# A change to a kernel

A Trainium2 kernel in raw Bass. Each change is traced through the code before it is run; then its result is given, and at the end why.

## The inputs

The reference program's inputs, by name, type and shape:

~~~text
x: float32 [32, 256, 64]
adj: float32 [256, 256]
L0_gnn_weight: float32 [320, 64]
L0_gnn_bias: float32 [64]
L1_gnn_Wh: float32 [8, 64, 128]
L1_gnn_bh: float32 [8, 128]
L1_gnn_W_out: float32 [1024, 64]
L1_gnn_b_out: float32 [64]
~~~

## The kernel

This version passes the check below. Parts that the changes do not touch are left out, as marked.

~~~python
import concourse.bass as bass
from concourse import mybir
from contextlib import ExitStack
P = 128
NEG_INF = 1e16
SLOPE = 0.01
EPS = 1e-5
MIX = "mix"
SLOTS = [0, 1, 2, 3, 4, 5, MIX, 6, 7]
LAG = dict(y=0, y_hi=0, y_lo=0, scores=0, values=1, weighted=1, mask=1, masked=2, shifted=1, transposed=2,
           exp=2, applied=3, reciprocal=3, normalised=3, part_hi=4, part_lo=3, back=4, back_sb=5,
           projected=5, biased=5, leaky=6, out_hi=6, out_lo=5, out=6)
def graph_block(nc, x, adj, l0_w, l0_b, wh, bh, w_out, b_out, out):
    F32 = mybir.dt.float32
    F32R = mybir.dt.float32r
    ALU = mybir.AluOpType
    ACT = mybir.ActivationFunctionType
    AX = mybir.AxisListType
    B, N, K = x.shape
    HEADS, _, D = wh.shape
    T = N // P
    NM = l0_w.shape[0] // K
    CB = 8
    CHUNKS = B // CB
    PAIRS = CB // 2
    BK = CB * K
    ctx = ExitStack()
    with ctx:
        def sb(name, shape, dt=F32):
            return ctx.enter_context(nc.sbuf_tensor(name, shape, dt))
        def sem(name):
            return ctx.enter_context(nc.semaphore(name))
        bank = [ctx.enter_context(nc.psum_tensor(f"bank{i}", [P, 512], F32)) for i in range(8)]
        ident = sb("ident", [P, P])
# ... lines 35 to 42 left out
        head_wt = sb("head_wt", [D, HEADS, 2, K])
        head_b_rows = sb("head_b_rows", [HEADS, D])
        head_b = sb("head_b", [D, HEADS])
        head_hi = sb("head_hi", [P, HEADS, D], F32R)
        head_lo = sb("head_lo", [P, HEADS, D], F32R)
        gram = sb("gram", [P, HEADS, P], F32R)
        out_w = sb("out_w", [P, HEADS, K])
        out_parts = sb("out_parts", [P, HEADS, 2, K], F32R)
        out_b = sb("out_b", [P, K])
# ... lines 52 to 76 left out
        pz = sb("pz", [P, 3, T, K])
        y = sb("y", [P, 2, N], F32R)
        pz_parts = sb("pz_parts", [P, 2, T, 2, K], F32R)
        pzt = sb("pzt", [P, 2, N], F32R)
        cat_raw = sb("cat_raw", [D, 2, N])
        cat = sb("cat", [D, 2, N])
        cat_hi = sb("cat_hi", [D, 2, N], F32R)
        cat_lo = sb("cat_lo", [D, 2, N], F32R)
        m_parts = sb("m_parts", [K, 2, N])
        m_ht = sb("m_ht", [K, N])
        m_hv = sb("m_hv", [P, T, K + 1])
        m_o = sb("m_o", [P, T, K])
        m_l = sb("m_l", [P, T, K])
        Y, HV, SC, ST, AV, CT, WO, ZT = bank
# ... lines 91 to 115 left out
        s_wt_sb = sem("head_weights_t_in_sbuf")
        s_w_hi = sem("head_weights_high")
        s_w_lo = sem("head_weights_low")
        s_gram = sem("gram_done")
        s_gram_hi = sem("gram_high")
        s_gram_lo = sem("gram_low")
# ... lines 122 to 128 left out
        a_av = sem("applied")
        a_rs = sem("reciprocal")
        a_pz = sem("normalised")
        h_y = sem("head_y_done")
        h_y_hi = sem("head_y_high")
        h_y_lo = sem("head_y_low")
        h_pz_hi = sem("head_normalised_high")
        h_pz_lo = sem("head_normalised_low")
        h_zt = sem("head_normalised_transposed")
        h_zt_sb = sem("head_normalised_t_in_sbuf")
        h_ct = sem("head_projected")
        h_cat = sem("head_projected_with_bias")
        h_lk = sem("head_leaky")
        h_cat_hi = sem("head_leaky_high")
        h_cat_lo = sem("head_leaky_low")
        h_wo = sem("head_projected_out")
        m_read = sem("mix_projection_read_out")
        m_ht_sb = sem("mix_ht_in_sbuf")
        m_tr = sem("mix_values_transposed")
        m_hv_sb = sem("mix_values_in_sbuf")
        m_bias = sem("mix_output_with_bias")
# ... lines 150 to 152 left out
        s_apart = sem("apart")
        MIX_AT = SLOTS.index(MIX)
        class Slot:
# ... lines 156 to 169 left out
            def at_or_later(self, n):
                return type(self.g) is not int or self.n >= n
            def after(self, heads):
                return type(self.g) is not int or self.heads > heads
            def head_before(self, k):
                at = self.at
                while k:
                    at -= 1
                    if SLOTS[at] != MIX:
                        k -= 1
                return slot_at(self.r, at)
        def slot_at(b, at):
            while at < 0:
                at += len(SLOTS)
                b = b - 1
            return Slot(b, at)
        def at_stage(b, p, stage):
            s = slot_at(b, p - LAG[stage])
            return s if s.exists else None
        def head_at(b, p, stage):
            s = at_stage(b, p, stage)
            return None if s is None or s.is_mix else s
        def mix_at(b, p, stage):
            s = at_stage(b, p, stage)
            return s if s is not None and s.is_mix else None
        def last_in_tile(b, p, stage):
            for back in (3, 6):
                s = slot_at(b, p - LAG[stage] - back)
                if s.exists:
                    return s
        def rounds(engine, body):
            body(0)
            body(1)
            with nc.Fori(2, B, engines=[engine]) as b:
                body(b)
            body(B)
            body(B + 1)
        def apart(eng):
            eng.sem_inc(s_apart, 1)
        block = ctx.enter_context(nc.Block())
        @block.sync
        def _(sp):
            xv = x.rearrange("b (p t) k -> p b (t k)", t=T)
            xd = xs[:, :, :, :].rearrange("p b t k -> p b (t k)")
            sp.dma_start(adj_raw[:, :, :], adj.rearrange("(p t) m -> p t m", t=T)).then_inc(s_ld_adj, 16)
            for c in range(CHUNKS):
                sp.dma_start(xd[:, c * CB:(c + 1) * CB, :], xv[:, c * CB:(c + 1) * CB, :]).then_inc(s_ld_x[c], 16)
            ov = out.rearrange("b (p t) k -> p b (t k)", t=T)
            def store(g):
                sp.wait_ge(m_y, g + 1)
                sp.dma_start(ov[:, bass.ds(g, 1), :], xd[:, bass.ds(g, 1), :]).then_inc(s_out, 16)
            with nc.Fori(0, B, engines=[mybir.EngineType.SP]) as g:
                store(g)
            sp.wait_ge(s_out, 16 * B)
        @block.gpsimd
        def _(pool):
# ... lines 226 to 251 left out
            def shift(b, p):
                s = at_stage(b, p, "shifted")
                if s is None:
                    return
                pool.wait_ge(a_nv, s.n)
                apart(pool)
                for t in range(T):
                    here = nv[:, s.at % 3, t, :]
                    last = pool.tensor_scalar(here, here, -1.0, nmax[:, s.at % 3, t:t + 1], ALU.mult, ALU.add)
                last.then_inc(a_dd, 1)
            def product_low(b, p):
                s = at_stage(b, p, "part_lo")
                if s is None:
                    return
                if s.is_mix:
                    pool.wait_ge(a_pz, s.n)
                    apart(pool)
                    pool.tensor_tensor(m_o[:, :, :], pz[:, s.at % 3, :, :],
                                       out_b[:, :].unsqueeze(1).broadcast_to([P, T, K]), ALU.add).then_inc(m_bias, 1)
                    return
                pool.wait_ge(h_pz_hi, s.heads)
                apart(pool)
                pool.tensor_tensor(pz_parts[:, s.kind % 2, :, 1, :], pz[:, s.at % 3, :, :],
                                   pz_parts[:, s.kind % 2, :, 0, :].bitcast(F32), ALU.subtract).then_inc(h_pz_lo, 1)
            def out_low(b, p):
                s = at_stage(b, p, "out_lo")
                if s is None:
                    return
                if s.is_mix:
                    pool.wait_ge(m_lk, s.mixes)
                    apart(pool)
                    here = xs[:, bass.ds(s.g, 1), :, :].rearrange("p b t k -> p (b t) k")
                    pool.tensor_tensor(here, m_l[:, :, :], here, ALU.add).then_inc(m_y, 1)
                    return
                pool.wait_ge(h_cat_hi, s.heads)
                if s.after(2):
                    pool.wait_ge(h_wo, s.heads - 2)
                apart(pool)
                pool.tensor_tensor(cat_lo[:, s.kind % 2, :], cat[:, s.kind % 2, :],
                                   cat_hi[:, s.kind % 2, :].bitcast(F32), ALU.subtract).then_inc(h_cat_lo, 1)
            def attend(b):
                for p in range(len(SLOTS)):
                    shift(b, p)
                    product_low(b, p)
                    out_low(b, p)
            rounds(mybir.EngineType.Pool, attend)
        @block.scalar
        def _(act):
            def ln_act(n):
                act.wait_ge(s_ln, 4 * n + 2)
                act.activation(sq[:, :, :, :], hn[:, n % 2, :, :, :], ACT.Square).then_inc(s_ln_sq, 1)
                act.wait_ge(s_ln, 4 * n + 3)
                act.activation(ln_std[:, :], ln_var[:, :], ACT.Sqrt, scale=1.0 / K, bias=eps[:, :]).then_inc(s_ln_std, 1)
            def adj_copy():
                act.wait_ge(s_adj_tp, 1)
                act.activation(adj_t[:, :, :].rearrange("p t n -> p (t n)"), bank[0][:, :], ACT.Copy).then_inc(s_adj_t, 1)
# ... lines 308 to 324 left out
            for c in range(CHUNKS):
                conv_act(c)
                if c + 2 < CHUNKS:
                    ln_act(c + 2)
            act.activation(head_hi[:, :, :], head_w[:, :, :], ACT.Copy).then_inc(s_w_hi, 1)
            act.activation(out_parts[:, :, 0, :], out_w[:, :, :], ACT.Copy).then_inc(s_w_hi, 1)
            act.wait_ge(s_wt, 1)
            for r in range(2):
                act.activation(head_wt[:, :, r, :], bank[0][:, :].rearrange("d (h k) -> d h k", h=HEADS),
                               ACT.Copy).then_inc(s_wt_sb, 1)
            act.activation(head_b[:, :], bank[1][:, 0:HEADS], ACT.Copy).then_inc(s_wt_sb, 1)
            for i in range(2):
                act.wait_ge(s_gram, i + 1)
                act.activation(gram[:, 4 * i:4 * i + 4, :].rearrange("p h k -> p (h k)"), bank[2 + i][:, :],
                               ACT.Copy).then_inc(s_gram_hi, 1)
            def doubled(c):
                act.wait_ge(s_hn, CHUNKS + T * (c + 1))
                if c >= 2:
                    act.wait_ge(s_xt, PAIRS * (c - 1))
                zc = z[:, c * CB:(c + 1) * CB, :, 0:K].rearrange("p b t k -> p t b k")
                for r in range(2):
                    act.activation(z_two[c % 2][:, :, :, r, :], zc, ACT.Copy).then_inc(s_two, 1)
# ... lines 347 to 350 left out
            for i in range(B // 2):
                act.wait_ge(s_xt, i + 1)
                act.activation(zt_hi[:, 2 * i:2 * i + 2, :].rearrange("k b n -> k (b n)"), bank[i % 2][:, :],
                               ACT.Copy).then_inc(s_xt_hi, 1)
                if i % PAIRS == PAIRS - 1 and i // PAIRS + 2 < CHUNKS:
                    ln_act(CHUNKS + i // PAIRS + 2)
                    doubled(i // PAIRS + 2)
            def y_high(b, p):
                s = at_stage(b, p, "y_hi")
                if s is None:
                    return
                if s.is_mix:
                    act.wait_ge(h_wo, (s.g + 1) * HEADS)
                    for r in range(2):
                        last = act.activation(m_parts[:, r, :], WO[r * K:(r + 1) * K, 0:N], ACT.Copy)
                    last.then_inc(m_read, 1)
                    return
                act.wait_ge(h_y, s.heads)
                if s.after(2):
                    act.wait_ge(a_sc, s.head_before(2).n)
                act.activation(y[:, s.kind % 2, :], Y[:, 0:N], ACT.Copy).then_inc(h_y_hi, 1)
            def values(b, p):
                s = mix_at(b, p, "values")
                if s is not None:
                    act.wait_ge(m_tr, s.mixes)
                    act.activation(m_hv[:, :, 0:K], HV[:, 0:T * K].rearrange("p (t k) -> p t k", t=T),
                                   ACT.Copy).then_inc(m_hv_sb, 1)
            def exponentials(b, p):
                s = at_stage(b, p, "exp")
                if s is None:
                    return
                act.wait_ge(a_st, s.n)
                before = last_in_tile(b, p, "exp")
                if before is not None:
                    act.wait_ge(a_av, before.n)
                act.activation(pt[:, s.at % 3, :, :].rearrange("p t n -> p (t n)"), ST[:, :], ACT.Exp).then_inc(a_pt, 1)
            def normalise(b, p):
                s = at_stage(b, p, "normalised")
                if s is None:
                    return
                act.wait_ge(a_rs, s.n)
                before = last_in_tile(b, p, "normalised")
                if before is not None:
                    act.wait_ge(m_bias if before.is_mix else h_pz_lo, before.mixes if before.is_mix else before.heads)
                for t in range(T):
                    last = act.activation(pz[:, s.at % 3, t, :], AV[:, t * (K + 1):t * (K + 1) + K], ACT.Copy,
                                          scale=rs[:, s.at % 3, t:t + 1])
                last.then_inc(a_pz, 1)
            def product_high(b, p):
                s = head_at(b, p, "part_hi")
                if s is None:
                    return
                act.wait_ge(a_pz, s.n)
                if s.after(2):
                    act.wait_ge(h_zt, s.heads - 2)
                act.activation(pz_parts[:, s.kind % 2, :, 0, :], pz[:, s.at % 3, :, :], ACT.Copy).then_inc(h_pz_hi, 1)
            def back_to_sbuf(b, p):
                s = head_at(b, p, "back_sb")
                if s is None:
                    return
                act.wait_ge(h_zt, s.heads)
                if s.after(2):
                    act.wait_ge(h_ct, s.heads - 2)
                act.activation(pzt[:, s.kind % 2, :], ZT[:, 0:N], ACT.Copy).then_inc(h_zt_sb, 1)
            def add_bias(b, p):
                s = head_at(b, p, "biased")
                if s is None:
                    return
                act.wait_ge(h_ct, s.heads)
                if s.after(2):
                    act.wait_ge(h_lk, s.heads - 2)
                act.activation(cat_raw[:, s.kind % 2, :], CT[:, 0:N], ACT.Identity, bias=head_b[:, s.kind:s.kind + 1])\
                   .then_inc(h_cat, 1)
            def out_high(b, p):
                s = head_at(b, p, "out_hi")
                if s is None:
                    return
                act.wait_ge(h_lk, s.heads)
                if s.after(2):
                    act.wait_ge(h_wo, s.heads - 2)
                act.activation(cat_hi[:, s.kind % 2, :], cat[:, s.kind % 2, :], ACT.Copy).then_inc(h_cat_hi, 1)
            def attend(b):
                for p in range(len(SLOTS)):
                    back_to_sbuf(b, p)
                    values(b, p)
                    product_high(b, p)
                    y_high(b, p)
                    out_high(b, p)
                    normalise(b, p)
                    exponentials(b, p)
                    add_bias(b, p)
            rounds(mybir.EngineType.Activation, attend)
        @block.vector
        def _(dve):
# ... lines 445 to 462 left out
                def wide(a):
                    return a[:, :].unsqueeze(2).broadcast_to([P, CB * T, K])
# ... lines 465 to 482 left out
            def first_norm(c):
                dve.wait_ge(s_ld_x[c], 16)
                if c >= 2:
                    dve.wait_ge(s_pt, 2 * (c - 1))
                layernorm(c, c)
            first_norm(0)
            first_norm(1)
            for c in range(CHUNKS):
                for t in range(T):
                    dve.wait_ge(s_cm, 3 * T * c + 2 * T + t + 1)
                    dve.wait_ge(s_xb, c + 1)
                    dve.tensor_tensor(xs[:, c * CB:(c + 1) * CB, t, :],
                                      bank[6 + t][:, :].rearrange("p (b k) -> p b k", b=CB),
                                      xb[:, c % 2, :, t, :], ALU.add).then_inc(s_x1, 1)
                if c + 2 < CHUNKS:
                    first_norm(c + 2)
            dve.wait_ge(s_w_hi, 2)
            dve.tensor_tensor(head_lo[:, :, :], head_w[:, :, :], head_hi[:, :, :].bitcast(F32), ALU.subtract).then_inc(s_w_lo, 1)
            dve.tensor_tensor(out_parts[:, :, 1, :], out_w[:, :, :], out_parts[:, :, 0, :].bitcast(F32), ALU.subtract).then_inc(s_w_lo, 1)
            for i in range(2):
                dve.wait_ge(s_gram_hi, i + 1)
                part = gram[K:P, 4 * i:4 * i + 4, :].rearrange("p h k -> p (h k)")
                dve.tensor_tensor(part, bank[2 + i][K:P, :], part.bitcast(F32), ALU.subtract).then_inc(s_gram_lo, 1)
            def low_parts(c):
                for i in range(c * PAIRS, (c + 1) * PAIRS):
                    dve.wait_ge(s_xt_hi, i + 1)
                    dve.tensor_tensor(zt_lo[:, 2 * i:2 * i + 2, :].rearrange("k b n -> k (b n)"), bank[i % 2][:, :],
                                      zt_hi[:, 2 * i:2 * i + 2, :].bitcast(F32).rearrange("k b n -> k (b n)"),
                                      ALU.subtract).then_inc(s_xt_lo, 1)
# ... lines 512 to 517 left out
            def weigh(b, p):
                s = at_stage(b, p, "weighted")
                if s is not None:
                    dve.wait_ge(a_sc, s.n)
                    dve.tensor_tensor(u[:, s.at % 3, :, :].rearrange("p t n -> p (t n)"), SC[:, :],
                                      neg_adj[:, :, :].rearrange("p t n -> p (t n)"), ALU.mult).then_inc(a_u, 1)
            def mask(b, p):
                s = at_stage(b, p, "mask")
                if s is not None:
                    dve.wait_ge(a_u, s.n)
                    if s.at_or_later(2):
                        dve.wait_ge(a_nv, s.n - 1)
                    dve.tensor_scalar(msk[:, :, :].rearrange("p t n -> p (t n)"),
                                      u[:, s.at % 3, :, :].rearrange("p t n -> p (t n)"), 0.0, NEG_INF,
                                      ALU.is_equal, ALU.mult).then_inc(a_msk, 1)
            def masked(b, p):
                s = at_stage(b, p, "masked")
                if s is None:
                    return
                dve.wait_ge(a_msk, s.n)
                before = last_in_tile(b, p, "masked")
                if before is not None:
                    dve.wait_ge(a_st, before.n)
                apart(dve)
                for t in range(T):
                    last = dve.tensor_tensor_reduce(nv[:, s.at % 3, t, :], msk[:, t, :], u[:, s.at % 3, t, :], 1.0, 3e38,
                                                    ALU.add, ALU.min, nmax[:, s.at % 3, t:t + 1])
                last.then_inc(a_nv, 1)
            def y_low(b, p):
                s = at_stage(b, p, "y_lo")
                if s is None:
                    return
                if s.is_mix:
                    dve.wait_ge(m_read, s.mixes)
                    dve.tensor_tensor(m_ht[:, :], m_parts[:, 0, :], m_parts[:, 1, :], ALU.add).then_inc(m_ht_sb, 1)
                    return
                dve.wait_ge(h_y_hi, s.heads)
                low = y[K:P, s.kind % 2, :]
                dve.tensor_tensor(low, Y[K:P, 0:N], low.bitcast(F32), ALU.subtract).then_inc(h_y_lo, 1)
            def reciprocal(b, p):
                s = at_stage(b, p, "reciprocal")
                if s is None:
                    return
                dve.wait_ge(a_av, s.n)
                before = last_in_tile(b, p, "reciprocal")
                if before is not None:
                    dve.wait_ge(a_pz, before.n)
                dve.reciprocal(rs[:, s.at % 3, :], AV[:, K:T * (K + 1):K + 1]).then_inc(a_rs, 1)
            def leaky(b, p):
                s = at_stage(b, p, "leaky")
                if s is None:
                    return
                if s.is_mix:
                    dve.wait_ge(m_bias, s.mixes)
                    dve.scalar_tensor_tensor(m_l[:, :, :], m_o[:, :, :], SLOPE, m_o[:, :, :],
                                             ALU.mult, ALU.max).then_inc(m_lk, 1)
                    return
                dve.wait_ge(h_cat, s.heads)
                if s.after(2):
                    dve.wait_ge(h_cat_lo, s.heads - 2)
                dve.scalar_tensor_tensor(cat[:, s.kind % 2, :], cat_raw[:, s.kind % 2, :], SLOPE,
                                         cat_raw[:, s.kind % 2, :], ALU.mult, ALU.max).then_inc(h_lk, 1)
            def attend(b):
                for p in range(len(SLOTS)):
                    masked(b, p)
                    weigh(b, p)
                    leaky(b, p)
                    mask(b, p)
                    reciprocal(b, p)
                    y_low(b, p)
            rounds(mybir.EngineType.DVE, attend)
        @block.tensor
        def _(pe):
# ... lines 591 to 634 left out
            for h in range(HEADS):
                pe.transpose(bank[0][:, h * K:(h + 1) * K], head_w[0:K, h, :], ident[0:K, 0:K])
            pe.transpose(bank[1][:, 0:HEADS], head_b_rows[:, :], ident[0:HEADS, 0:HEADS]).then_inc(s_wt, 1)
            pe.wait_ge(s_wt_sb, 3)
            for i in range(2):
                for h in range(4 * i, 4 * i + 4):
                    two = head_wt[:, h, :, :].rearrange("d r k -> d (r k)")
                    last = pe.matmul(bank[2 + i][:, (h % 4) * P:(h % 4 + 1) * P], two, two, start=True, stop=True)
                last.then_inc(s_gram, 1)
# ... lines 644 to 655 left out
            pe.wait_ge(s_gram_lo, 2)
            pe.wait_ge(s_w_lo, 2)
            pe.wait_ge(s_negadj, 1)
            def weights_y(b, p):
                s = head_at(b, p, "y")
                if s is None:
                    return
                if s.after(1):
                    pe.wait_ge(h_y_lo, s.heads - 1)
                for i, part in enumerate((zt_hi, zt_lo)):
                    last = pe.matmul(Y[:, 0:N], gram[:, s.kind, :], part[:, bass.ds(s.g, 1), :].rearrange("k b n -> k (b n)"),
                                     start=(i == 0), stop=(i == 1))
                last.then_inc(h_y, 1)
            def scores(b, p):
                s = at_stage(b, p, "scores")
                if s is None:
                    return
                pe.wait_ge(m_ht_sb if s.is_mix else h_y_lo, s.mixes if s.is_mix else s.heads)
                if s.at_or_later(2):
                    pe.wait_ge(a_u, s.n - 1)
                if s.is_mix:
                    apart(pe)
                    for t in range(T):
                        last = pe.matmul(SC[:, t * N:(t + 1) * N], m_ht[:, t * P:(t + 1) * P], m_ht[:, :],
                                         start=True, stop=True)
                    last.then_inc(a_sc, 1)
                    for t in range(T):
                        last = pe.transpose(HV[:, t * K:(t + 1) * K], m_ht[:, t * P:(t + 1) * P], ident[0:K, 0:K])
                    last.then_inc(m_tr, 1)
                    return
                for t in range(T):
                    for i, part in enumerate((zt_hi, zt_lo)):
                        last = pe.matmul(SC[:, t * N:(t + 1) * N], y[:, s.kind % 2, t * P:(t + 1) * P],
                                         part[:, bass.ds(s.g, 1), :].rearrange("k b n -> k (b n)"),
                                         start=(i == 0), stop=(i == 1))
                last.then_inc(a_sc, 1)
            def transpose(b, p):
                s = at_stage(b, p, "transposed")
                if s is None:
                    return
                pe.wait_ge(a_dd, s.n)
                if s.at_or_later(2):
                    pe.wait_ge(a_pt, s.n - 1)
                for col in range(T):
                    for t in range(T):
                        last = pe.transpose(ST[:, col * N + t * P:col * N + (t + 1) * P],
                                            nv[:, s.at % 3, t, col * P:(col + 1) * P], ident[:, :])
                last.then_inc(a_st, 1)
            def apply(b, p):
                s = at_stage(b, p, "applied")
                if s is None:
                    return
                pe.wait_ge(a_pt, s.n)
                if s.is_mix:
                    pe.wait_ge(m_hv_sb, s.mixes)
                if s.at_or_later(2):
                    pe.wait_ge(a_pz, s.n - 1)
                for t in range(T):
                    for m in range(T):
                        val = m_hv[:, m, :] if s.is_mix else z[:, bass.ds(s.g, 1), m, :].rearrange("p b k -> p (b k)")
                        last = pe.matmul(AV[:, t * (K + 1):(t + 1) * (K + 1)], pt[:, s.at % 3, m, t * P:(t + 1) * P],
                                         val, start=(m == 0), stop=(m == T - 1))
                last.then_inc(a_av, 1)
            def transpose_back(b, p):
                s = head_at(b, p, "back")
                if s is None:
                    return
                pe.wait_ge(h_pz_lo, s.heads)
                if s.after(1):
                    pe.wait_ge(h_zt_sb, s.heads - 1)
                for t in range(T):
                    last = pe.transpose(ZT[:, t * P:(t + 1) * P],
                                        pz_parts[:, s.kind % 2, t, :, :].bitcast(F32).rearrange("p r k -> p (r k)"),
                                        ident[:, :])
                last.then_inc(h_zt, 1)
            def project(b, p):
                s = head_at(b, p, "projected")
                if s is None:
                    return
                pe.wait_ge(h_zt_sb, s.heads)
                if s.after(1):
                    pe.wait_ge(h_cat, s.heads - 1)
                for i, part in enumerate((head_hi, head_lo)):
                    last = pe.matmul(CT[:, 0:N], part[:, s.kind, :], pzt[:, s.kind % 2, :], start=(i == 0), stop=(i == 1))
                last.then_inc(h_ct, 1)
            def project_out(b, p):
                s = head_at(b, p, "out")
                if s is None:
                    return
                pe.wait_ge(h_cat_lo, s.heads)
                if s.kind == 0 and s.after(1):
                    pe.wait_ge(m_read, s.g)
                two = out_parts[:, s.kind, :, :].rearrange("d r k -> d (r k)")
                for i, part in enumerate((cat_hi, cat_lo)):
                    last = pe.matmul(WO[:, 0:N], two, part[:, s.kind % 2, :], start=(s.kind == 0 and i == 0),
                                     stop=(s.kind == HEADS - 1 and i == 1), skip_group_check=True)
                last.then_inc(h_wo, 1)
            def attend(b):
                for p in range(len(SLOTS)):
                    weights_y(b, p)
                    apply(b, p)
                    project(b, p)
                    transpose(b, p)
                    transpose_back(b, p)
                    scores(b, p)
                    project_out(b, p)
            rounds(mybir.EngineType.PE, attend)
_INS = ["x", "adj", "L0_gnn_weight", "L0_gnn_bias", "L1_gnn_Wh", "L1_gnn_bh", "L1_gnn_W_out", "L1_gnn_b_out"]
_OUTS = [((32, 256, 64), "float32")]
def kernel(**inputs):
# ... lines 766 to 771 left out
    for name in _INS:
        a = _np.ascontiguousarray(inputs[name])
        arrays[f"in_{name}_dram"] = a
        args.append(nc.dram_tensor(f"in_{name}_dram", a.shape, _mybir.dt.from_np(a.dtype), kind="ExternalInput").ap())
    for i, (shape, dtype) in enumerate(_OUTS):
        dt = _mybir.dt.from_np(_np.dtype(dtype))
        args.append(nc.dram_tensor(f"out_{i}_dram", shape, dt, kind="ExternalOutput").ap())
# ... lines 779 to 783 left out
~~~

## The check

Each version is built for the chip and then run in the instruction-level simulator with its race detector on. The run must end, and the outputs must be finite and agree with the reference within bounds. A version can fail by a data race, a semaphore race, a deadlock, NaN or inf, wrong values, a read of memory that it has not written, or a refusal by the build. The simulator fills memory that was never written with NaN and refuses most reads of bytes that still belong to an earlier tile.

## Change 1, to the kernel above

~~~diff
--- before.py
+++ after.py
@@ -6,10 +6,10 @@
 SLOPE = 0.01
 EPS = 1e-5
 MIX = "mix"
-SLOTS = [0, 1, 2, 3, 4, 5, MIX, 6, 7]
-LAG = dict(y=0, y_hi=0, y_lo=0, scores=0, values=1, weighted=1, mask=1, masked=2, shifted=1, transposed=2,
-           exp=2, applied=3, reciprocal=3, normalised=3, part_hi=4, part_lo=3, back=4, back_sb=5,
-           projected=5, biased=5, leaky=6, out_hi=6, out_lo=5, out=6)
+SLOTS = [0, 1, 2, 3, 4, 5, 6, 7, MIX]
+LAG = dict(y=0, y_hi=0, read=-1, y_lo=0, scores=1, values=2, weighted=1, mask=2, masked=2, shifted=0,
+           transposed=3, exp=3, applied=4, reciprocal=4, normalised=4, mix_bias=2, back=4, part_hi=5,
+           part_lo=6, projected=7, biased=6, leaky=6, mix_leaky=6, residual=5, out=8)
 def graph_block(nc, x, adj, l0_w, l0_b, wh, bh, w_out, b_out, out):
     F32 = mybir.dt.float32
     F32R = mybir.dt.float32r
@@ -42,12 +42,11 @@
         head_w = sb("head_w", [P, HEADS, D])
         head_wt = sb("head_wt", [D, HEADS, 2, K])
         head_b_rows = sb("head_b_rows", [HEADS, D])
-        head_b = sb("head_b", [D, HEADS])
+        head_b = sb("head_b", [D, 2, HEADS])
         head_hi = sb("head_hi", [P, HEADS, D], F32R)
         head_lo = sb("head_lo", [P, HEADS, D], F32R)
-        gram = sb("gram", [P, HEADS, P], F32R)
+        gram = sb("gram", [P, HEADS, K], F32R)
         out_w = sb("out_w", [P, HEADS, K])
-        out_parts = sb("out_parts", [P, HEADS, 2, K], F32R)
         out_b = sb("out_b", [P, K])
         eps = sb("eps", [P, 1])
         xs = sb("xs", [P, B, T, K])
@@ -74,17 +73,14 @@
         nmax = sb("nmax", [P, 3, T])
         pt = sb("pt", [P, 3, T, N])
         rs = sb("rs", [P, 3, T])
-        pz = sb("pz", [P, 3, T, K])
+        pz = sb("pz", [P, 2, T, 2, K])
         y = sb("y", [P, 2, N], F32R)
-        pz_parts = sb("pz_parts", [P, 2, T, 2, K], F32R)
         pzt = sb("pzt", [P, 2, N], F32R)
-        cat_raw = sb("cat_raw", [D, 2, N])
+        cat_raw = sb("cat_raw", [D, 2, 2, N])
         cat = sb("cat", [D, 2, N])
-        cat_hi = sb("cat_hi", [D, 2, N], F32R)
-        cat_lo = sb("cat_lo", [D, 2, N], F32R)
-        m_parts = sb("m_parts", [K, 2, N])
         m_ht = sb("m_ht", [K, N])
         m_hv = sb("m_hv", [P, T, K + 1])
+        m_pz = sb("m_pz", [P, T, K])
         m_o = sb("m_o", [P, T, K])
         m_l = sb("m_l", [P, T, K])
         Y, HV, SC, ST, AV, CT, WO, ZT = bank
@@ -129,20 +125,16 @@
         a_av = sem("applied")
         a_rs = sem("reciprocal")
         a_pz = sem("normalised")
-        h_y = sem("head_y_done")
+        p_y = sem("pair_y_done")
+        p_zt = sem("pair_normalised_transposed")
         h_y_hi = sem("head_y_high")
         h_y_lo = sem("head_y_low")
-        h_pz_hi = sem("head_normalised_high")
-        h_pz_lo = sem("head_normalised_low")
-        h_zt = sem("head_normalised_transposed")
-        h_zt_sb = sem("head_normalised_t_in_sbuf")
+        h_pzt_hi = sem("head_normalised_t_high")
+        h_pzt_lo = sem("head_normalised_t_low")
         h_ct = sem("head_projected")
         h_cat = sem("head_projected_with_bias")
         h_lk = sem("head_leaky")
-        h_cat_hi = sem("head_leaky_high")
-        h_cat_lo = sem("head_leaky_low")
         h_wo = sem("head_projected_out")
-        m_read = sem("mix_projection_read_out")
         m_ht_sb = sem("mix_ht_in_sbuf")
         m_tr = sem("mix_values_transposed")
         m_hv_sb = sem("mix_values_in_sbuf")
@@ -167,6 +159,12 @@
                 self.mixes = self.g + 1
                 if not self.is_mix:
                     self.heads = self.g * HEADS + (self.kind + 1)
+                    self.pairs = self.g * (HEADS // 2) + (self.kind // 2 + 1)
+                    self.half = self.kind // 2 % 2
+                    self.odd = self.kind % 2
+                    self.rows = slice(self.odd * K, (self.odd + 1) * K)
+                    self.other_rows = slice((1 - self.odd) * K, (2 - self.odd) * K)
+                    self.columns = slice(self.half * N, (self.half + 1) * N)
             def at_or_later(self, n):
                 return type(self.g) is not int or self.n >= n
             def after(self, heads):
@@ -182,6 +180,9 @@
             while at < 0:
                 at += len(SLOTS)
                 b = b - 1
+            while at >= len(SLOTS):
+                at -= len(SLOTS)
+                b = b + 1
             return Slot(b, at)
         def at_stage(b, p, stage):
             s = slot_at(b, p - LAG[stage])
@@ -259,41 +260,36 @@
                     here = nv[:, s.at % 3, t, :]
                     last = pool.tensor_scalar(here, here, -1.0, nmax[:, s.at % 3, t:t + 1], ALU.mult, ALU.add)
                 last.then_inc(a_dd, 1)
-            def product_low(b, p):
-                s = at_stage(b, p, "part_lo")
-                if s is None:
-                    return
-                if s.is_mix:
+            def mix_bias(b, p):
+                s = mix_at(b, p, "mix_bias")
+                if s is not None:
                     pool.wait_ge(a_pz, s.n)
                     apart(pool)
-                    pool.tensor_tensor(m_o[:, :, :], pz[:, s.at % 3, :, :],
-                                       out_b[:, :].unsqueeze(1).broadcast_to([P, T, K]), ALU.add).then_inc(m_bias, 1)
-                    return
-                pool.wait_ge(h_pz_hi, s.heads)
+                    pool.tensor_tensor(m_o[:, :, :], m_pz[:, :, :], out_b[:, :].unsqueeze(1).broadcast_to([P, T, K]),
+                                       ALU.add).then_inc(m_bias, 1)
+            def leaky(b, p):
+                s = head_at(b, p, "leaky")
+                if s is None:
+                    return
+                pool.wait_ge(h_cat, s.heads)
+                if s.after(2):
+                    pool.wait_ge(h_wo, s.heads - 2)
                 apart(pool)
-                pool.tensor_tensor(pz_parts[:, s.kind % 2, :, 1, :], pz[:, s.at % 3, :, :],
-                                   pz_parts[:, s.kind % 2, :, 0, :].bitcast(F32), ALU.subtract).then_inc(h_pz_lo, 1)
-            def out_low(b, p):
-                s = at_stage(b, p, "out_lo")
-                if s is None:
-                    return
-                if s.is_mix:
+                pool.tensor_tensor(cat[:, s.odd, :], cat_raw[:, s.odd, 0, :], cat_raw[:, s.odd, 1, :],
+                                   ALU.max).then_inc(h_lk, 1)
+            def residual(b, p):
+                s = mix_at(b, p, "residual")
+                if s is not None:
                     pool.wait_ge(m_lk, s.mixes)
                     apart(pool)
                     here = xs[:, bass.ds(s.g, 1), :, :].rearrange("p b t k -> p (b t) k")
                     pool.tensor_tensor(here, m_l[:, :, :], here, ALU.add).then_inc(m_y, 1)
-                    return
-                pool.wait_ge(h_cat_hi, s.heads)
-                if s.after(2):
-                    pool.wait_ge(h_wo, s.heads - 2)
-                apart(pool)
-                pool.tensor_tensor(cat_lo[:, s.kind % 2, :], cat[:, s.kind % 2, :],
-                                   cat_hi[:, s.kind % 2, :].bitcast(F32), ALU.subtract).then_inc(h_cat_lo, 1)
             def attend(b):
                 for p in range(len(SLOTS)):
+                    leaky(b, p)
+                    mix_bias(b, p)
+                    residual(b, p)
                     shift(b, p)
-                    product_low(b, p)
-                    out_low(b, p)
             rounds(mybir.EngineType.Pool, attend)
         @block.scalar
         def _(act):
@@ -327,16 +323,14 @@
                 if c + 2 < CHUNKS:
                     ln_act(c + 2)
             act.activation(head_hi[:, :, :], head_w[:, :, :], ACT.Copy).then_inc(s_w_hi, 1)
-            act.activation(out_parts[:, :, 0, :], out_w[:, :, :], ACT.Copy).then_inc(s_w_hi, 1)
             act.wait_ge(s_wt, 1)
             for r in range(2):
                 act.activation(head_wt[:, :, r, :], bank[0][:, :].rearrange("d (h k) -> d h k", h=HEADS),
                                ACT.Copy).then_inc(s_wt_sb, 1)
-            act.activation(head_b[:, :], bank[1][:, 0:HEADS], ACT.Copy).then_inc(s_wt_sb, 1)
-            for i in range(2):
-                act.wait_ge(s_gram, i + 1)
-                act.activation(gram[:, 4 * i:4 * i + 4, :].rearrange("p h k -> p (h k)"), bank[2 + i][:, :],
-                               ACT.Copy).then_inc(s_gram_hi, 1)
+            act.activation(head_b[:, 0, :], bank[1][:, 0:HEADS], ACT.Copy)
+            act.activation(head_b[:, 1, :], bank[1][:, 0:HEADS], ACT.Copy, scale=SLOPE).then_inc(s_wt_sb, 1)
+            act.wait_ge(s_gram, 1)
+            act.activation(gram[:, :, :].rearrange("p h k -> p (h k)"), bank[2][:, :], ACT.Copy).then_inc(s_gram_hi, 1)
             def doubled(c):
                 act.wait_ge(s_hn, CHUNKS + T * (c + 1))
                 if c >= 2:
@@ -355,20 +349,19 @@
                 if i % PAIRS == PAIRS - 1 and i // PAIRS + 2 < CHUNKS:
                     ln_act(CHUNKS + i // PAIRS + 2)
                     doubled(i // PAIRS + 2)
+            def read(b, p):
+                s = mix_at(b, p, "read")
+                if s is not None:
+                    act.wait_ge(h_wo, (s.g + 1) * HEADS)
+                    act.activation(m_ht[:, :], WO[0:K, 0:N], ACT.Copy).then_inc(m_ht_sb, 1)
             def y_high(b, p):
-                s = at_stage(b, p, "y_hi")
-                if s is None:
-                    return
-                if s.is_mix:
-                    act.wait_ge(h_wo, (s.g + 1) * HEADS)
-                    for r in range(2):
-                        last = act.activation(m_parts[:, r, :], WO[r * K:(r + 1) * K, 0:N], ACT.Copy)
-                    last.then_inc(m_read, 1)
-                    return
-                act.wait_ge(h_y, s.heads)
+                s = head_at(b, p, "y_hi")
+                if s is None:
+                    return
+                act.wait_ge(p_y, s.pairs)
                 if s.after(2):
                     act.wait_ge(a_sc, s.head_before(2).n)
-                act.activation(y[:, s.kind % 2, :], Y[:, 0:N], ACT.Copy).then_inc(h_y_hi, 1)
+                act.activation(y[s.rows, s.odd, :], Y[s.rows, s.columns], ACT.Copy).then_inc(h_y_hi, 1)
             def values(b, p):
                 s = mix_at(b, p, "values")
                 if s is not None:
@@ -389,29 +382,21 @@
                 if s is None:
                     return
                 act.wait_ge(a_rs, s.n)
-                before = last_in_tile(b, p, "normalised")
-                if before is not None:
-                    act.wait_ge(m_bias if before.is_mix else h_pz_lo, before.mixes if before.is_mix else before.heads)
-                for t in range(T):
-                    last = act.activation(pz[:, s.at % 3, t, :], AV[:, t * (K + 1):t * (K + 1) + K], ACT.Copy,
+                if not s.is_mix and s.after(4):
+                    act.wait_ge(p_zt, s.pairs - 2)
+                for t in range(T):
+                    here = m_pz[:, t, :] if s.is_mix else pz[:, s.half, t, s.odd, :]
+                    last = act.activation(here, AV[:, t * (K + 1):t * (K + 1) + K], ACT.Copy,
                                           scale=rs[:, s.at % 3, t:t + 1])
                 last.then_inc(a_pz, 1)
             def product_high(b, p):
                 s = head_at(b, p, "part_hi")
                 if s is None:
                     return
-                act.wait_ge(a_pz, s.n)
-                if s.after(2):
-                    act.wait_ge(h_zt, s.heads - 2)
-                act.activation(pz_parts[:, s.kind % 2, :, 0, :], pz[:, s.at % 3, :, :], ACT.Copy).then_inc(h_pz_hi, 1)
-            def back_to_sbuf(b, p):
-                s = head_at(b, p, "back_sb")
-                if s is None:
-                    return
-                act.wait_ge(h_zt, s.heads)
+                act.wait_ge(p_zt, s.pairs)
                 if s.after(2):
                     act.wait_ge(h_ct, s.heads - 2)
-                act.activation(pzt[:, s.kind % 2, :], ZT[:, 0:N], ACT.Copy).then_inc(h_zt_sb, 1)
+                act.activation(pzt[s.rows, s.odd, :], ZT[s.rows, s.columns], ACT.Copy).then_inc(h_pzt_hi, 1)
             def add_bias(b, p):
                 s = head_at(b, p, "biased")
                 if s is None:
@@ -419,25 +404,18 @@
                 act.wait_ge(h_ct, s.heads)
                 if s.after(2):
                     act.wait_ge(h_lk, s.heads - 2)
-                act.activation(cat_raw[:, s.kind % 2, :], CT[:, 0:N], ACT.Identity, bias=head_b[:, s.kind:s.kind + 1])\
-                   .then_inc(h_cat, 1)
-            def out_high(b, p):
-                s = head_at(b, p, "out_hi")
-                if s is None:
-                    return
-                act.wait_ge(h_lk, s.heads)
-                if s.after(2):
-                    act.wait_ge(h_wo, s.heads - 2)
-                act.activation(cat_hi[:, s.kind % 2, :], cat[:, s.kind % 2, :], ACT.Copy).then_inc(h_cat_hi, 1)
+                source = CT[:, s.odd * N:(s.odd + 1) * N]
+                act.activation(cat_raw[:, s.odd, 0, :], source, ACT.Identity, bias=head_b[:, 0, s.kind:s.kind + 1])
+                act.activation(cat_raw[:, s.odd, 1, :], source, ACT.Identity, bias=head_b[:, 1, s.kind:s.kind + 1],
+                               scale=SLOPE).then_inc(h_cat, 1)
             def attend(b):
                 for p in range(len(SLOTS)):
-                    back_to_sbuf(b, p)
+                    y_high(b, p)
                     values(b, p)
-                    product_high(b, p)
-                    y_high(b, p)
-                    out_high(b, p)
                     normalise(b, p)
                     exponentials(b, p)
+                    read(b, p)
+                    product_high(b, p)
                     add_bias(b, p)
             rounds(mybir.EngineType.Activation, attend)
         @block.vector
@@ -496,13 +474,11 @@
                                       xb[:, c % 2, :, t, :], ALU.add).then_inc(s_x1, 1)
                 if c + 2 < CHUNKS:
                     first_norm(c + 2)
-            dve.wait_ge(s_w_hi, 2)
+            dve.wait_ge(s_w_hi, 1)
             dve.tensor_tensor(head_lo[:, :, :], head_w[:, :, :], head_hi[:, :, :].bitcast(F32), ALU.subtract).then_inc(s_w_lo, 1)
-            dve.tensor_tensor(out_parts[:, :, 1, :], out_w[:, :, :], out_parts[:, :, 0, :].bitcast(F32), ALU.subtract).then_inc(s_w_lo, 1)
-            for i in range(2):
-                dve.wait_ge(s_gram_hi, i + 1)
-                part = gram[K:P, 4 * i:4 * i + 4, :].rearrange("p h k -> p (h k)")
-                dve.tensor_tensor(part, bank[2 + i][K:P, :], part.bitcast(F32), ALU.subtract).then_inc(s_gram_lo, 1)
+            dve.wait_ge(s_gram_hi, 1)
+            part = gram[K:P, :, :].rearrange("p h k -> p (h k)")
+            dve.tensor_tensor(part, bank[2][K:P, :], part.bitcast(F32), ALU.subtract).then_inc(s_gram_lo, 1)
             def low_parts(c):
                 for i in range(c * PAIRS, (c + 1) * PAIRS):
                     dve.wait_ge(s_xt_hi, i + 1)
@@ -544,16 +520,12 @@
                                                     ALU.add, ALU.min, nmax[:, s.at % 3, t:t + 1])
                 last.then_inc(a_nv, 1)
             def y_low(b, p):
-                s = at_stage(b, p, "y_lo")
-                if s is None:
-                    return
-                if s.is_mix:
-                    dve.wait_ge(m_read, s.mixes)
-                    dve.tensor_tensor(m_ht[:, :], m_parts[:, 0, :], m_parts[:, 1, :], ALU.add).then_inc(m_ht_sb, 1)
+                s = head_at(b, p, "y_lo")
+                if s is None:
                     return
                 dve.wait_ge(h_y_hi, s.heads)
-                low = y[K:P, s.kind % 2, :]
-                dve.tensor_tensor(low, Y[K:P, 0:N], low.bitcast(F32), ALU.subtract).then_inc(h_y_lo, 1)
+                dve.tensor_tensor(y[s.other_rows, s.odd, :], Y[s.rows, s.columns], y[s.rows, s.odd, :].bitcast(F32),
+                                  ALU.subtract).then_inc(h_y_lo, 1)
             def reciprocal(b, p):
                 s = at_stage(b, p, "reciprocal")
                 if s is None:
@@ -563,27 +535,27 @@
                 if before is not None:
                     dve.wait_ge(a_pz, before.n)
                 dve.reciprocal(rs[:, s.at % 3, :], AV[:, K:T * (K + 1):K + 1]).then_inc(a_rs, 1)
-            def leaky(b, p):
-                s = at_stage(b, p, "leaky")
-                if s is None:
-                    return
-                if s.is_mix:
+            def mix_leaky(b, p):
+                s = mix_at(b, p, "mix_leaky")
+                if s is not None:
                     dve.wait_ge(m_bias, s.mixes)
                     dve.scalar_tensor_tensor(m_l[:, :, :], m_o[:, :, :], SLOPE, m_o[:, :, :],
                                              ALU.mult, ALU.max).then_inc(m_lk, 1)
-                    return
-                dve.wait_ge(h_cat, s.heads)
-                if s.after(2):
-                    dve.wait_ge(h_cat_lo, s.heads - 2)
-                dve.scalar_tensor_tensor(cat[:, s.kind % 2, :], cat_raw[:, s.kind % 2, :], SLOPE,
-                                         cat_raw[:, s.kind % 2, :], ALU.mult, ALU.max).then_inc(h_lk, 1)
+            def product_low(b, p):
+                s = head_at(b, p, "part_lo")
+                if s is None:
+                    return
+                dve.wait_ge(h_pzt_hi, s.heads)
+                dve.tensor_tensor(pzt[s.other_rows, s.odd, :], ZT[s.rows, s.columns],
+                                  pzt[s.rows, s.odd, :].bitcast(F32), ALU.subtract).then_inc(h_pzt_lo, 1)
             def attend(b):
                 for p in range(len(SLOTS)):
+                    mask(b, p)
+                    mix_leaky(b, p)
+                    product_low(b, p)
+                    reciprocal(b, p)
                     masked(b, p)
                     weigh(b, p)
-                    leaky(b, p)
-                    mask(b, p)
-                    reciprocal(b, p)
                     y_low(b, p)
             rounds(mybir.EngineType.DVE, attend)
         @block.tensor
@@ -636,11 +608,10 @@
                 pe.transpose(bank[0][:, h * K:(h + 1) * K], head_w[0:K, h, :], ident[0:K, 0:K])
             pe.transpose(bank[1][:, 0:HEADS], head_b_rows[:, :], ident[0:HEADS, 0:HEADS]).then_inc(s_wt, 1)
             pe.wait_ge(s_wt_sb, 3)
-            for i in range(2):
-                for h in range(4 * i, 4 * i + 4):
-                    two = head_wt[:, h, :, :].rearrange("d r k -> d (r k)")
-                    last = pe.matmul(bank[2 + i][:, (h % 4) * P:(h % 4 + 1) * P], two, two, start=True, stop=True)
-                last.then_inc(s_gram, 1)
+            for h in range(HEADS):
+                two = head_wt[:, h, :, :].rearrange("d r k -> d (r k)")
+                last = pe.matmul(bank[2][:, h * K:(h + 1) * K], two, head_wt[:, h, 0, :], start=True, stop=True)
+            last.then_inc(s_gram, 1)
             for i in range(B // 2):
                 c = i // PAIRS
                 pe.wait_ge(s_two, 2 * (c + 1))
@@ -653,19 +624,20 @@
                                             z_two[c % 2][:, t, g, :, :].rearrange("p r k -> p (r k)"), ident[:, :])
                 last.then_inc(s_xt, 1)
             pe.wait_ge(s_xt_lo, B // 2)
-            pe.wait_ge(s_gram_lo, 2)
-            pe.wait_ge(s_w_lo, 2)
+            pe.wait_ge(s_gram_lo, 1)
+            pe.wait_ge(s_w_lo, 1)
             pe.wait_ge(s_negadj, 1)
             def weights_y(b, p):
                 s = head_at(b, p, "y")
-                if s is None:
-                    return
-                if s.after(1):
-                    pe.wait_ge(h_y_lo, s.heads - 1)
+                if s is None or s.odd:
+                    return
+                if s.after(4):
+                    pe.wait_ge(h_y_lo, s.heads - 3)
+                two = gram[:, s.kind:s.kind + 2, :].rearrange("k h m -> k (h m)")
                 for i, part in enumerate((zt_hi, zt_lo)):
-                    last = pe.matmul(Y[:, 0:N], gram[:, s.kind, :], part[:, bass.ds(s.g, 1), :].rearrange("k b n -> k (b n)"),
+                    last = pe.matmul(Y[:, s.columns], two, part[:, bass.ds(s.g, 1), :].rearrange("k b n -> k (b n)"),
                                      start=(i == 0), stop=(i == 1))
-                last.then_inc(h_y, 1)
+                last.then_inc(p_y, 1)
             def scores(b, p):
                 s = at_stage(b, p, "scores")
                 if s is None:
@@ -685,7 +657,7 @@
                     return
                 for t in range(T):
                     for i, part in enumerate((zt_hi, zt_lo)):
-                        last = pe.matmul(SC[:, t * N:(t + 1) * N], y[:, s.kind % 2, t * P:(t + 1) * P],
+                        last = pe.matmul(SC[:, t * N:(t + 1) * N], y[:, s.odd, t * P:(t + 1) * P],
                                          part[:, bass.ds(s.g, 1), :].rearrange("k b n -> k (b n)"),
                                          start=(i == 0), stop=(i == 1))
                 last.then_inc(a_sc, 1)
@@ -718,47 +690,44 @@
                 last.then_inc(a_av, 1)
             def transpose_back(b, p):
                 s = head_at(b, p, "back")
-                if s is None:
-                    return
-                pe.wait_ge(h_pz_lo, s.heads)
-                if s.after(1):
-                    pe.wait_ge(h_zt_sb, s.heads - 1)
-                for t in range(T):
-                    last = pe.transpose(ZT[:, t * P:(t + 1) * P],
-                                        pz_parts[:, s.kind % 2, t, :, :].bitcast(F32).rearrange("p r k -> p (r k)"),
-                                        ident[:, :])
-                last.then_inc(h_zt, 1)
+                if s is None or not s.odd:
+                    return
+                pe.wait_ge(a_pz, s.n)
+                if s.after(4):
+                    pe.wait_ge(h_pzt_lo, s.heads - 4)
+                for t in range(T):
+                    last = pe.transpose(ZT[:, s.half * N + t * P:s.half * N + (t + 1) * P],
+                                        pz[:, s.half, t, :, :].rearrange("p h k -> p (h k)"), ident[:, :])
+                last.then_inc(p_zt, 1)
             def project(b, p):
                 s = head_at(b, p, "projected")
                 if s is None:
                     return
-                pe.wait_ge(h_zt_sb, s.heads)
-                if s.after(1):
-                    pe.wait_ge(h_cat, s.heads - 1)
+                pe.wait_ge(h_pzt_lo, s.heads)
+                if s.after(2):
+                    pe.wait_ge(h_cat, s.heads - 2)
                 for i, part in enumerate((head_hi, head_lo)):
-                    last = pe.matmul(CT[:, 0:N], part[:, s.kind, :], pzt[:, s.kind % 2, :], start=(i == 0), stop=(i == 1))
+                    last = pe.matmul(CT[:, s.odd * N:(s.odd + 1) * N], part[:, s.kind, :], pzt[:, s.odd, :],
+                                     start=(i == 0), stop=(i == 1))
                 last.then_inc(h_ct, 1)
             def project_out(b, p):
                 s = head_at(b, p, "out")
                 if s is None:
                     return
-                pe.wait_ge(h_cat_lo, s.heads)
+                pe.wait_ge(h_lk, s.heads)
                 if s.kind == 0 and s.after(1):
-                    pe.wait_ge(m_read, s.g)
-                two = out_parts[:, s.kind, :, :].rearrange("d r k -> d (r k)")
-                for i, part in enumerate((cat_hi, cat_lo)):
-                    last = pe.matmul(WO[:, 0:N], two, part[:, s.kind % 2, :], start=(s.kind == 0 and i == 0),
-                                     stop=(s.kind == HEADS - 1 and i == 1), skip_group_check=True)
-                last.then_inc(h_wo, 1)
+                    pe.wait_ge(m_ht_sb, s.g)
+                pe.matmul(WO[0:K, 0:N], out_w[:, s.kind, :], cat[:, s.odd, :], start=(s.kind == 0),
+                          stop=(s.kind == HEADS - 1), skip_group_check=True).then_inc(h_wo, 1)
             def attend(b):
                 for p in range(len(SLOTS)):
                     weights_y(b, p)
+                    project(b, p)
                     apply(b, p)
-                    project(b, p)
                     transpose(b, p)
-                    transpose_back(b, p)
                     scores(b, p)
                     project_out(b, p)
+                    transpose_back(b, p)
             rounds(mybir.EngineType.PE, attend)
 _INS = ["x", "adj", "L0_gnn_weight", "L0_gnn_bias", "L1_gnn_Wh", "L1_gnn_bh", "L1_gnn_W_out", "L1_gnn_b_out"]
 _OUTS = [((32, 256, 64), "float32")]
~~~

### Trace

1. Inventory, in diff order.
- `SLOTS` puts MIX last (index 8) and `LAG` is retimed, with `read=-1`.
- `head_b`, `gram`, `pz`, `cat_raw` are reshaped. `m_pz` is new. `out_parts`, `pz_parts`, `cat_hi`, `cat_lo`, `m_parts` go.
- Semaphores `p_y`, `p_zt`, `h_pzt_hi`, `h_pzt_lo` replace the old ones.
- `Slot` gains `pairs`, `half`, `odd`, `rows`, `columns`. `slot_at` wraps forward.
- Pool: `mix_bias`, `leaky` (max of two rows), `residual`.
- ACT: one gram copy from `bank[2]`, `read`, half-bank `y_high` and `product_high`, and two-form `add_bias`.
- DVE: `y_low`, `product_low`, `mix_leaky`.
- PE: pairwise `weights_y` and `transpose_back`, halves of Y, ZT and CT, and an fp32 `project_out` into `WO[0:K]`.

2. Setup values. `gram` is 8 heads times 64 columns, which is 512 fp32 or exactly one bank. Its result is G at rows 0 to 63 and again at 64 to 127. ACT rounds all rows and DVE puts the remainder in `gram[K:P]`. The counts are `s_gram` 1, `s_gram_hi` 1, `s_gram_lo` 1, `s_w_hi` 1, `s_w_lo` 1, and `s_wt_sb` two plus one, or 3. Each wait matches.

3. Is the arithmetic still right? For head 1, Y rows 64 to 127 hold its product. The high part lands in y rows 64 to 127 and the low in rows 0 to 63, and the sum over the doubled z is indifferent to that order. `pzt` has the same form against doubled `head_hi`. `cat_raw` holds x+b and 0.01(x+b), whose max is leaky. For DVE, one input is PSUM and one is SBUF on the same rows; only the output start moves, to another 64-row half. Pool operands are all SBUF. Values close.

4. Does the MIX placement hang? Counting round 1 as slots 9 to 17, head 7 of graph 0 is slot 7 and its `project_out` is at PE step 15. `read` for MIX slot 17 is at ACT step 16. Its `scores` is at PE step 18. Head 0's next `project_out`, slot 9, is at PE step 17 and waits `m_ht_sb`, given at ACT step 16. The hidden part of `Slot` sets g and n, so those values are not guessed.

5. Do low Pool lags hang? Pool step p: `leaky(p-6)` needs `add_bias(p-6)` at ACT step p, which needs `project(p-6)` at PE step p+1; that needs `product_low(p-6)` at DVE step p. None of these needs `shift(p)`, since `transpose(p)` comes at PE step p+3. `leaky(s)` also waits `h_wo` for s-2, at PE step s+6; the transpose before it is slot s+3, already shifted by Pool. For MIX at m, `mix_bias` at Pool m+2 waits `normalise(m)` at ACT m+4, and `residual` at Pool m+5 waits DVE m+6, where only `mask(m+4)` precedes it. Shift m+4 was issued. No cycle appears.

6. SBUF reuse. `pz[:, half]` is rewritten after `p_zt >= s.pairs - 2`, the previous holder of that half. `cat_raw` waits `h_lk` two heads back, `cat` waits `h_wo` two back, `pzt` waits `h_ct` two back, and `y` waits `a_sc` of `head_before(2)`. `m_pz` loses its direct wait; the following Pool shifts feed `a_dd`, then PE, then the next `normalise`, a round later. In round B `last_in_tile` finds nothing for MIX, but `read` waits on `h_wo` from PE step 15 of that count, behind the previous MIX's transpose at 11 and apply at 12; the Trainium skill's page on PSUM states matmuls complete in program order. These close.

7. Y bank. Heads 0 and 1 use columns 0 to 255, heads 2 and 3 columns 256 to 511, heads 4 and 5 columns 0 to 255. At head 4, `pe.wait_ge(h_y_lo, s.heads - 3)` is 5-3=2, so heads 0 and 1 are out of that half and no bytes overlap. Are heads 2 and 3 done reading the bank? PE has passed `scores` of head 2 (step 3), which waited `h_y_lo >= 3`. Head 3's scores comes later in step 4, after `weights_y`. Nothing printed orders the matmul into `Y[:, 0:256]` after `y_high` or `y_low` of head 3, reading `Y[64:128, 256:512]`. The matmul writes all 128 partitions, so bank and quadrants coincide. At the first pair boundary, head 2 has no `h_y_lo` wait at all (`after(4)` is false) and head 1's reads are likewise open against its write.

8. Is that a fault when the columns differ? The PSUM page of the Trainium skill says a TensorE write against a ScalarE or VectorE read in the same bank and quadrant collides even at disjoint columns, raising an error and corrupting data. The old code waited `h_y_lo` at `heads - 1`, draining the bank first.

9. ZT and CT. `transpose_back` at odd head 5 waits `h_pzt_lo >= 6-4=2`. The other half holds heads 2 and 3: `product_low` of head 3 is DVE step 9 and the transpose is PE step 9, but the transpose waits `a_pz` of head 5, whose `reciprocal` follows that `product_low` on DVE. CT: `project` of head 2 waits `h_cat >= 1`, while `add_bias` of head 1 reads `CT[:, 256:512]` as PE writes `CT[:, 0:256]`. `project` follows directly on `h_pzt_lo`, which does not depend on `h_cat` of head 1. CT repeats the pattern.

10. ACT against DVE inside Y: `y_high` of head 3 is on rows 64 to 127 and `y_low` of head 2 on rows 0 to 63, different quadrants. `y_high` of head 4 waits `a_sc` of head 2, hence its low part. ZT behaves alike through `h_ct`. These pairs are clean.

11. Weighing. No deadlock, wrong value or illegal operand was found. Byte-level ordering holds wherever traced. What remains is bank sharing between a PE write and ACT or DVE reads in Y and CT, first met in Y at head 2 against head 1. The check counts a PSUM bank conflict as a data race, so that is the expected failure. The doubt is whether its detector compares whole banks or only bytes; if only bytes, the version is expected to pass.

Verdict before the run: it fails with a data race (chance of passing: 42 in 100).

### Result

The version was refused by the build.

~~~text
AssertionError: tensor_tensor on nc.gpsimd: max with in0 dt.float32, in1 dt.float32 and out dt.float32 has no Pool-engine datapath: with a floating-point out the Pool engine runs only pow, or add, subtract and mult on floating-point inputs (neuron-cc: NCC_IBIR766 "the Pool engine only supports pow/add/subtract/mult for float TensorTensor", or NCC_IXCG966 / NCC_IXCG083 when in0 is a 32- or 64-bit integer); use nc.vector.tensor_tensor
  line 293, in _: rounds(mybir.EngineType.Pool, attend)
  line 202, in rounds: body(0)
  line 289, in attend: leaky(b, p)
  line 278, in leaky: pool.tensor_tensor(cat[:, s.odd, :], cat_raw[:, s.odd, 0, :], cat_raw[:, s.odd, 1, :],
~~~

## Trying a fix

The message refuses `tensor_tensor` on `nc.gpsimd`: `max` with both inputs and the output in `dt.float32`. With a floating-point output, Pool runs only pow, add, subtract and mult. The change moved `leaky` from DVE to Pool and made it `ALU.max` over the two fp32 rows of `cat_raw`; building round 0 reaches it through `body(0)`. Step 3 checked only that Pool's operands lie in SBUF. The other printed Pool `tensor_tensor` calls only add. The repair can take the maximum on an engine that has it, keeping the two-form `cat_raw` and both waits. DVE fits, as the message suggests. Lag 7 places it after `product_low`, whose result `project` and `add_bias` need first, and before `project_out` at lag 8; lag 6 ahead of `product_low` would deadlock.

~~~diff
--- before.py
+++ after.py
@@ -10,5 +10,5 @@
 LAG = dict(y=0, y_hi=0, read=-1, y_lo=0, scores=1, values=2, weighted=1, mask=2, masked=2, shifted=0,
            transposed=3, exp=3, applied=4, reciprocal=4, normalised=4, mix_bias=2, back=4, part_hi=5,
-           part_lo=6, projected=7, biased=6, leaky=6, mix_leaky=6, residual=5, out=8)
+           part_lo=6, projected=7, biased=6, leaky=7, mix_leaky=6, residual=5, out=8)
 def graph_block(nc, x, adj, l0_w, l0_b, wh, bh, w_out, b_out, out):
     F32 = mybir.dt.float32
@@ -268,14 +268,4 @@
                     pool.tensor_tensor(m_o[:, :, :], m_pz[:, :, :], out_b[:, :].unsqueeze(1).broadcast_to([P, T, K]),
                                        ALU.add).then_inc(m_bias, 1)
-            def leaky(b, p):
-                s = head_at(b, p, "leaky")
-                if s is None:
-                    return
-                pool.wait_ge(h_cat, s.heads)
-                if s.after(2):
-                    pool.wait_ge(h_wo, s.heads - 2)
-                apart(pool)
-                pool.tensor_tensor(cat[:, s.odd, :], cat_raw[:, s.odd, 0, :], cat_raw[:, s.odd, 1, :],
-                                   ALU.max).then_inc(h_lk, 1)
             def residual(b, p):
                 s = mix_at(b, p, "residual")
@@ -287,5 +277,4 @@
             def attend(b):
                 for p in range(len(SLOTS)):
-                    leaky(b, p)
                     mix_bias(b, p)
                     residual(b, p)
@@ -542,4 +531,13 @@
                     dve.scalar_tensor_tensor(m_l[:, :, :], m_o[:, :, :], SLOPE, m_o[:, :, :],
                                              ALU.mult, ALU.max).then_inc(m_lk, 1)
+            def leaky(b, p):
+                s = head_at(b, p, "leaky")
+                if s is None:
+                    return
+                dve.wait_ge(h_cat, s.heads)
+                if s.after(2):
+                    dve.wait_ge(h_wo, s.heads - 2)
+                dve.tensor_tensor(cat[:, s.odd, :], cat_raw[:, s.odd, 0, :], cat_raw[:, s.odd, 1, :],
+                                  ALU.max).then_inc(h_lk, 1)
             def product_low(b, p):
                 s = head_at(b, p, "part_lo")
@@ -553,4 +551,5 @@
                     mask(b, p)
                     mix_leaky(b, p)
+                    leaky(b, p)
                     product_low(b, p)
                     reciprocal(b, p)
~~~

DVE has the fp32 maximum, so the refusal should go. At DVE step q, `leaky` of slot q-7 needs PE's `project` at step q and ACT's `add_bias` at step q-1; both rest only on DVE steps up to q-1, so no cycle is expected. The counts of `h_lk` stay the same. The larger risk is hidden: steps 7 and 9 show PE writing one half of Y or CT while ACT or DVE may read the other half, which a bank-wide detector would report. Chance of passing: 62 in 100.

The patched version failed with a data race.

~~~text
PsumBankConflict: PSUM bank conflict (core 0): PE WRITE(bank0) and the earlier Activation READ(bank0) both use PSUM bank 0, partitions 64-95, and nothing orders them: the earlier instruction is Activation instruction #73 and engine PE is only synchronized with Activation instructions through #72. Two engines may not access one 2048-byte PSUM bank within the same 32-partition quadrant at the same time, reads included and whether or not their bytes overlap (here partitions 64-127 on Activation and 0-127 on PE): the bank is one single-ported RAM per partition and the hardware does not arbitrate. On trn2 the NEFF runs to completion and NRT reports TRAINIUM_NC_ERROR_TYPE_PSUM_COLLISION (NRT_EXEC_COMPLETED_WITH_ERR, code 1004), a colliding read can return corrupted data and a colliding Activation or DVE write is mostly dropped; measured for every pairing of a PE write, an Activation read or write and a DVE read or write in one block, clean across quadrants and across banks. Order the two with a semaphore wait, or put them on different banks. (neuron-cc's scheduler fences such pairs, in a p
~~~

### A second try, on top of the first

The first fault is gone; moving `leaky` let the build finish, and the bank sharing of step 7 now shows. The message, cut at its end, sets a PE write to bank 0, which is `Y`, against Activation #73 on partitions 64-127, with PE synchronized only through #72. An odd head's `y_high` reads those rows; likely this is head 1's, against head 2's `weights_y`. That call has no `h_y_lo` wait: 3 heads fail `after(4)`; later pairs wait only for `heads - 3`. Other columns are no protection. `project` waiting `heads - 2` shares `CT`, and `transpose_back` waits `heads - 4` on `ZT`. The repair can let each writer wait for every earlier reader of its bank: `heads - 1`, `heads - 2` and `heads - 1`. This keeps the pairing and the half-bank layout.

~~~diff
--- before.py
+++ after.py
@@ -631,6 +631,6 @@
                 if s is None or s.odd:
                     return
-                if s.after(4):
-                    pe.wait_ge(h_y_lo, s.heads - 3)
+                if s.after(1):
+                    pe.wait_ge(h_y_lo, s.heads - 1)
                 two = gram[:, s.kind:s.kind + 2, :].rearrange("k h m -> k (h m)")
                 for i, part in enumerate((zt_hi, zt_lo)):
@@ -693,6 +693,6 @@
                     return
                 pe.wait_ge(a_pz, s.n)
-                if s.after(4):
-                    pe.wait_ge(h_pzt_lo, s.heads - 4)
+                if s.after(2):
+                    pe.wait_ge(h_pzt_lo, s.heads - 2)
                 for t in range(T):
                     last = pe.transpose(ZT[:, s.half * N + t * P:s.half * N + (t + 1) * P],
@@ -704,6 +704,6 @@
                     return
                 pe.wait_ge(h_pzt_lo, s.heads)
-                if s.after(2):
-                    pe.wait_ge(h_cat, s.heads - 2)
+                if s.after(1):
+                    pe.wait_ge(h_cat, s.heads - 1)
                 for i, part in enumerate((head_hi, head_lo)):
                     last = pe.matmul(CT[:, s.odd * N:(s.odd + 1) * N], part[:, s.kind, :], pzt[:, s.odd, :],
~~~

The three waits drain Y, ZT and CT before PE writes again. No cycle appears: `weights_y` at PE step q needs DVE step q-1, `transpose_back` at the end of PE step q needs `product_low` of DVE step q, which rests on ACT step q-1, and `project` needs ACT step q-2. ACT and DVE pairs in Y and ZT are already ordered through `a_sc` and `h_ct`; SC, ST, AV and WO are drained. Left-out setup lines and buffer reuse remain the risk. Chance of passing: 83 in 100.

The patched version passed the check.

The pass confirms the move of the maximum to DVE and the three whole-bank waits together; the patched version was not run on a chip. It cures both faults. The second try calls the ACT and DVE pairs in `Y` and `ZT` ordered through `a_sc` and `h_ct`; that holds for accesses to the same rows, while those of neighbouring heads may be unordered and are safe because they lie in different quadrants, as step 10 says. No run showed a conflict in `ZT` or `CT`, so those two waits are not proven singly. Given up are the Pool placement of the head's `leaky` and the overlap of a PE write to one half of `Y` or `CT` with reads of the other.

## Why change 1 failed

The first rule is the message's: with a floating-point output, Pool takes a `tensor_tensor` only for some operations, so the operation together with the dtypes decides, whatever the values or the counts. Before the change the maximum was part of a `scalar_tensor_tensor` on DVE.

The second rule comes from the first try's message: two engines need an order within a bank and quadrant even when their bytes differ. The old waits at `s.heads - 1` drained `Y`, `ZT` and `CT` before each PE write.

On a chip. The build refuses this version, so no program exists and nothing reaches a chip.

The trace in hindsight. Step 3 went wrong. It says "whose max is leaky" and then "Pool operands are all SBUF", so it checked the formula and the memory but not the pair of operation and engine. Step 11 repeats this as "No deadlock, wrong value or illegal operand was found." The printed code showed a new Pool operation: the Pool `tensor_tensor` calls printed before the change use only `ALU.add` and `ALU.subtract`, and the leaky max stood on DVE.

Steps 7 and 8 name the second fault, and the first try's run bears it out in Y. It also settles the doubt of step 11: the detector compares whole banks per quadrant. The verdict still named the wrong failure for this version, and step 11's expectation of a pass under a byte-wise detector was wrong too, because the build refuses the version before any detector runs. The counts of steps 7 and 9 hold: head 2 has no `h_y_lo` wait, and `project` of head 2 waits `h_cat >= 1`. Before `transpose_back` of head 5, PE step 9 also runs `project` of head 2, which waits `h_pzt_lo >= 3`, so head 2's reads of ZT are finished. The patched version orders all three banks.

Step 4 declines to guess the hidden `g` yet needs MIX slot 17 to belong to graph 0.

To carry over. When an elementwise step moves from DVE to Pool, check the ALU operation together with the dtypes against what the Pool engine accepts, besides memory and order: by this message a float32 `tensor_tensor` with `ALU.max` is refused there, while add, subtract and mult are accepted.
